# A change to a kernel

A Trainium2 kernel in Tile for eight cores. Each change is traced through the code before it is run; then its result is given, and at the end why.

## The inputs

From the reference program:

~~~python
kernel_name = 'mk_seq_postln_d1_jaxref_r4_46268c'
~~~

The reference program's inputs, by name, type and shape, before any split over the cores:

~~~text
L0_attn_x: bfloat16 [1, 4096, 256]
L0_attn_W_attn: bfloat16 [256, 768]
L0_attn_b_attn: bfloat16 [768]
L0_attn_W_proj: bfloat16 [256, 256]
L0_attn_b_proj: bfloat16 [256]
L0_ffn_w1_w: bfloat16 [1024, 256]
L0_ffn_w1_s: bfloat16 [1024]
L0_ffn_w2_w: bfloat16 [1024, 256]
L0_ffn_w2_s: bfloat16 [1024]
L0_ffn_h1_w: bfloat16 [1024, 1024]
L0_ffn_h1_s: bfloat16 [1024]
L0_ffn_h2_w: bfloat16 [1024, 1024]
L0_ffn_h2_s: bfloat16 [1024]
L0_ffn_w3_w: bfloat16 [256, 1024]
L0_ffn_w3_s: bfloat16 [256]
~~~

## The kernel

This version passes the check below.

~~~python
import ml_dtypes
import numpy as np
import concourse.bass as bass
import concourse.tile as tile
from concourse import mybir
BF = mybir.dt.bfloat16
F32 = mybir.dt.float32
ACT = mybir.ActivationFunctionType
ALU = mybir.AluOpType
T, C, H, D, HID = 4096, 256, 16, 16, 1024
NR = 8
NEG = -30000.0
def input_shard_spec() -> dict[str, tuple]:
    return {}
def _consts():
    mask = np.zeros((NR, 128, 16))
    p = np.arange(128)[:, None]
    for r in range(NR):
        mask[r] = np.where(p > 8 * np.arange(16)[None, :] + r, 0.0, 1.0)
    j = np.arange(512)
    i0 = 8 * np.arange(512)
    augk = np.zeros((128, 4, 512))
    augq = np.zeros((128, 4, 512))
    kc = np.zeros((128, 8, 4))
    qc = np.zeros((NR, 128, 4))
    for g in range(4):
        for s in range(4):
            slope = 2.0 ** -(4 * g + s + 1)
            b = 32 * s + 16
            augk[b, g] = slope * ((j >> 4) << 4)
            kc[b, :, g] = slope * 512 * np.arange(8)
            augk[b + 1, g] = slope * (j & 15)
            augk[b + 2 : b + 4, g] = 1
            augq[b : b + 2, g] = 1
            augq[b + 2, g] = -slope * ((i0 >> 4) << 4)
            augq[b + 3, g] = -slope * (i0 & 15)
            qc[:, b + 3, g] = -slope * np.arange(NR)
    f32 = dict(kc=kc.astype(np.float32), qc=qc.astype(np.float32))
    bf = dict(ident=np.eye(128), mask=mask, augk=augk, augq=augq)
    bf = {k: np.asarray(v, dtype=np.float32).astype(ml_dtypes.bfloat16) for k, v in bf.items()}
    return bf | f32
WIN = [None] * 16
def _head_banks(c, h):
    w = WIN[h]
    items = []
    for kb in range(8 * c + 8):
        a = max(0, 16 * (kb - 8 * c))
        b = 128 if w is None else min(128, 16 * (kb - 8 * c) + 16 + w // 8)
        if b > a:
            items.append((kb, a, b))
    wide = [x for x in items if x[0] < 8 * c]
    diag = {kb - 8 * c: (kb, a, b) for kb, a, b in items if kb >= 8 * c}
    order = (0, 1, 7, 2, 6, 3, 5, 4) if w is None else range(8)
    banks, cur, n = [], [], 0
    for kb, a, b in wide + [diag[t] for t in order]:
        if n + b - a > 512:
            banks.append((h, cur, n))
            cur, n = [], 0
        cur.append((kb, a, b, n))
        n += b - a
    banks.append((h, cur, n))
    return [(h, segs, n, [o for kb, a, b, o in segs if kb >= 8 * c]) for h, segs, n in banks]
def _runs(offs):
    offs = sorted(offs)
    runs = []
    while offs:
        best = [offs[0]]
        for o in offs[1:]:
            st = o - offs[0]
            r = [offs[0]]
            while r[-1] + st in offs:
                r.append(r[-1] + st)
            if len(r) > len(best):
                best = r
        runs.append((best[0], best[1] - best[0] if len(best) > 1 else 16, len(best)))
        offs = [o for o in offs if o not in best]
    return runs
def _tiles(c, g):
    per = [_head_banks(c, 4 * g + s) for s in range(4)]
    order = []
    for k in range(max(map(len, per))):
        for s in range(4):
            if k < len(per[s]):
                order.append(per[s][k])
    order.sort(key=lambda b: -b[2])
    return [order[i : i + 2] for i in range(0, len(order), 2)]
def kernel(tc: tile.TileContext, ins: dict, outs: list) -> None:
    nc = tc.nc
    def bass_strided(p, bi, nb, o, st, ct):
        if o + st * ct <= 512:
            v = p[:, bi : bi + nb, o : o + st * ct]
            return v.rearrange("p b (k s) -> p b k s", s=st)[:, :, :, 0:16]
        lo = 512 - st * ct
        v = p[:, bi : bi + nb, lo:512]
        return v.rearrange("p b (k s) -> p b k s", s=st)[:, :, :, o - lo : o - lo + 16]
    x = ins["L0_attn_x"]
    out = outs[0]
    cst = {k: nc.inline_tensor(v, name="cst_" + k) for k, v in _consts().items()}
    with (
        tc.tile_pool(name="per", bufs=1) as per,
        tc.tile_pool(name="rot", bufs=2) as rot,
        tc.tile_pool(name="small", bufs=4) as small,
        tc.tile_pool(name="pp", bufs=6) as ppool,
        tc.tile_pool(name="sps", bufs=3, space=bass.MemoryType.PSUM) as sps,
        tc.tile_pool(name="bgps", bufs=1, space=bass.MemoryType.PSUM) as bgps,
        tc.tile_pool(name="accps", bufs=1, space=bass.MemoryType.PSUM) as accps,
    ):
        ident = per.tile([128, 128], BF, name="ident")
        mask = per.tile([128, 16], BF, name="mask")
        augk = per.tile([128, 4, 512], BF, name="augk")
        augq = per.tile([128, 4, 512], BF, name="augq")
        qct = per.tile([128, 4], F32, name="qct")
        kc = per.tile([128, 8, 4], F32, name="kc")
        qc = per.tile([128, 4], F32, name="qc")
        bcol = per.tile([128, 12], BF, name="bcol")
        bprow = per.tile([1, 256], BF, name="bprow")
        cprow = per.tile([1, 256], BF, name="cprow")
        wa = per.tile([128, 2, 768], BF, name="wa")
        wq = per.tile([128, 2, 16, 32], BF, name="wq")
        wk = per.tile([128, 2, 16, 32], BF, name="wk")
        wp = per.tile([128, 4, 256], BF, name="wp")
        xown = per.tile([128, 4, 256], BF, name="xown")
        xownT = per.tile([128, 2, 512], BF, name="xownT")
        KT = per.tile([128, 4, T], BF, name="KT")
        QT = per.tile([128, 4, 512], BF, name="QT")
        V = per.tile([128, 32, 16, 18], BF, name="V")
        yT = per.tile([128, 4, 512], BF, name="yT")
        z32 = per.tile([128, 4, 256], F32, name="z32")
        zT = per.tile([128, 2, 512], BF, name="zT")
        w1T = per.tile([128, 2, HID], BF, name="w1T")
        w2T = per.tile([128, 2, HID], BF, name="w2T")
        h1T = per.tile([128, 8, HID], BF, name="h1T")
        h2T = per.tile([128, 8, HID], BF, name="h2T")
        w3T = per.tile([128, 8, C], BF, name="w3T")
        ws = per.tile([128, 4, 8], BF, name="ws")
        wsf = per.tile([128, 3, 8], F32, name="wsf")
        s3b = per.tile([128, 256], BF, name="s3b")
        res = per.tile([128, 4, 256], BF, name="res")
        mhalf = per.tile([128, 1], F32, name="mhalf")
        pid = nc.sync.partition_id()
        xs = x.rearrange("o t c -> (o t) c")
        xTs = {}
        def load_xT(sc):
            xTs[sc] = rot.tile([128, 2, 512], BF, name="xT", tag="xT", bufs=4)
            nc.sync.dma_start_transpose(out=xTs[sc][:], in_=xs[512 * sc : 512 * sc + 512, :])
        acc = accps.tile([128, 128], F32, name="acc")
        zt = per.tile([128, 512], BF, name="zt")
        nc.vector.memset(zt[:], 0.0)
        nc.vector.memset(acc[:], 0.0)
        def warm(k):
            ps = bgps.tile([128, 512], F32, name="bgw", tag="bg")
            for _ in range(k):
                nc.tensor.matmul(ps[:], lhsT=zt[:, 0:128], rhs=zt[:], start=True, stop=True, skip_group_check=True)
        wattn = ins["L0_attn_W_attn"]
        battn = ins["L0_attn_b_attn"]
        bview = battn.rearrange("(t g s d) -> s d (t g)", t=3, g=4, s=4)
        wsrc = wattn.rearrange("(k p) n -> p k n", p=128)
        load_xT(0)
        load_xT(1)
        xownr = x.rearrange("o (q r) c -> (o r) q c", r=8)
        nc.scalar.dma_start(out=wa[:, :, 256:512], in_=wsrc[:, :, 256:512])
        nc.scalar.dma_start(out=augk[:, 0:1], in_=cst["augk"][:, 0:1, :])
        nc.scalar.dma_start(out=kc[:], in_=cst["kc"][:, :, :])
        nc.scalar.dma_start(out=wa[:, :, 0:256], in_=wsrc[:, :, 0:256])
        pid = nc.sync.partition_id()
        nc.sync.dma_start_transpose(out=xownT[:], in_=xownr[bass.ds(pid, 1)].rearrange("o q c -> (o q) c"))
        nc.vector.memset(bcol[:], 0.0)
        for s in range(4):
            nc.scalar.dma_start(out=bcol[32 * s : 32 * s + 16, :], in_=bview[s])
        nc.scalar.dma_start(out=augq[:, 0:1], in_=cst["augq"][:, 0:1, :])
        nc.sync.dma_start(out=qct[:], in_=cst["qc"][bass.ds(pid, 1)].rearrange("o p c -> (o p) c"))
        nc.sync.dma_start(out=mask[:], in_=cst["mask"][bass.ds(pid, 1)].rearrange("o p c -> (o p) c"))
        nc.scalar.dma_start(out=wa[:, :, 512:768], in_=wsrc[:, :, 512:768])
        nc.scalar.dma_start(out=augk[:, 1:4], in_=cst["augk"][:, 1:4, :])
        nc.scalar.dma_start(out=augq[:, 1:4], in_=cst["augq"][:, 1:4, :])
        load_xT(2)
        load_xT(3)
        nc.scalar.dma_start(out=ident[:], in_=cst["ident"][:, :])
        xr = x.rearrange("o (b u r) c -> (o r) u b c", b=4, u=128, r=8)
        nc.sync.dma_start(out=xown[:], in_=xr[bass.ds(pid, 1)].rearrange("o u b c -> (o u) b c"))
        nc.vector.memset(wk[:], 0.0)
        nc.vector.memset(wq[:], 0.0)
        nc.vector.memset(mhalf[:], -0.5)
        wav = wa[:].rearrange("p k (t h d) -> p k t h d", t=3, d=16)
        for k in range(2):
            nc.vector.tensor_copy(wk[:, k, :, 0:16], wav[:, k, 1])
        for k in range(2):
            nc.vector.tensor_scalar(out=wq[:, k, :, 0:16], in0=wav[:, k, 0], scalar1=0.25, scalar2=None, op0=ALU.mult)
        nc.vector.scalar_tensor_tensor(out=qc[:], in0=bcol[:, 0:4], scalar=0.25, in1=qct[:], op0=ALU.mult, op1=ALU.add)
        nc.gpsimd.memset(V[:, 0:8, :, 16:17], 1.0)
        nc.gpsimd.memset(wp[:], 0.0)
        nc.gpsimd.memset(V[:, 8:32, :, 16:17], 1.0)
        wproj = ins["L0_attn_W_proj"].rearrange("(g s d) n -> s d g n", g=4, s=4)
        for s in range(4):
            nc.gpsimd.dma_start(out=wp[32 * s : 32 * s + 16], in_=wproj[s])
        nc.gpsimd.dma_start(out=bprow[:], in_=ins["L0_attn_b_proj"].rearrange("(o n) -> o n", o=1))
        for q, nm in enumerate(("w1", "w2", "h1", "h2")):
            nc.gpsimd.dma_start(out=ws[:, q, :], in_=ins["L0_ffn_%s_s" % nm].rearrange("(t p) -> p t", p=128))
        nc.gpsimd.dma_start(
            out=s3b[:], in_=ins["L0_ffn_w3_s"].rearrange("(o n) -> o n", o=1).to_broadcast([128, 256])
        )
        for sc in range(4, 8):
            load_xT(sc)
        for nm, dst in (("w1", w1T), ("w2", w2T), ("h1", h1T), ("h2", h2T), ("w3", w3T)):
            wsrc = ins["L0_ffn_%s_w" % nm]
            rows = wsrc.shape[0]
            st = 512 if rows > 512 else rows
            for q in range(0, rows, st):
                nc.sync.dma_start_transpose(out=dst[:, :, q : q + st], in_=wsrc[q : q + st, :])
        wkv = wk[:].rearrange("p k h d -> p k (h d)")
        wqv = wq[:].rearrange("p k h d -> p k (h d)")
        def k_evac(sc, g, ps):
            nc.vector.scalar_tensor_tensor(
                out=KT[:, g, 512 * sc : 512 * sc + 512], in0=ps, scalar=kc[:, sc, g : g + 1],
                in1=augk[:, g, :], op0=ALU.add, op1=ALU.add,
            )
        def u_K2(ch, g):
            def f():
                ps = sps.tile([128, 2, 512], F32, name="sc", tag="sc")
                for q in range(2):
                    for k in range(2):
                        nc.tensor.matmul(
                            ps[:, q, :], lhsT=wkv[:, k, 128 * g : 128 * g + 128], rhs=xTs[2 * ch + q][:, k, :],
                            start=(k == 0), stop=(k == 1),
                        )
                for q in range(2):
                    k_evac(2 * ch + q, g, ps[:, q, :])
            return 0.86, f, None
        def u_K(sc, g):
            def f():
                ps = bgps.tile([128, 512], F32, name="bg", tag="bg")
                for k in range(2):
                    nc.tensor.matmul(
                        ps[:], lhsT=wkv[:, k, 128 * g : 128 * g + 128], rhs=xTs[sc][:, k, :], start=(k == 0), stop=(k == 1)
                    )
                k_evac(sc, g, ps[:])
            return 0.45, f, None
        def u_V(sc):
            def f():
                ps = sps.tile([128, 4, 256], F32, name="scv", tag="sc")
                for b in range(4):
                    for k in range(2):
                        nc.tensor.matmul(
                            ps[:, b, :], lhsT=xTs[sc][:, k, 128 * b : 128 * b + 128], rhs=wa[:, k, 512:768],
                            start=(k == 0), stop=(k == 1),
                        )
                nc.scalar.copy(out=V[:, 4 * sc : 4 * sc + 4, :, 0:16], in_=ps[:].rearrange("p b (h d) -> p b h d", d=16))
            return 0.86, f, None
        def u_V1(sc, hf):
            def f():
                ps = bgps.tile([128, 2, 256], F32, name="bgv", tag="bg")
                for b in range(2):
                    for k in range(2):
                        nc.tensor.matmul(
                            ps[:, b, :], lhsT=xTs[sc][:, k, 256 * hf + 128 * b : 256 * hf + 128 * b + 128],
                            rhs=wa[:, k, 512:768], start=(k == 0), stop=(k == 1),
                        )
                kb = 4 * sc + 2 * hf
                nc.vector.tensor_copy(V[:, kb : kb + 2, :, 0:16], ps[:].rearrange("p b (h d) -> p b h d", d=16))
            return 0.45, f, None
        def u_Q(g):
            def f():
                ps = bgps.tile([128, 512], F32, name="bg", tag="bg")
                for k in range(2):
                    nc.tensor.matmul(
                        ps[:], lhsT=wqv[:, k, 128 * g : 128 * g + 128], rhs=xownT[:, k, :], start=(k == 0), stop=(k == 1)
                    )
                nc.vector.scalar_tensor_tensor(
                    out=QT[:, g, :], in0=ps[:], scalar=qc[:, g : g + 1], in1=augq[:, g, :], op0=ALU.add, op1=ALU.add
                )
            return 0.45, f, None
        def u_consts():
            ps = bgps.tile([128, 256], F32, name="psk", tag="bg")
            for g in range(4):
                nc.tensor.matmul(ps[0:1, :], lhsT=bcol[:, 8 + g : 9 + g], rhs=wp[:, g, :], start=(g == 0), stop=(g == 3))
            nc.vector.tensor_tensor(out=cprow[:], in0=ps[0:1, :], in1=bprow[:], op=ALU.add)
            nc.gpsimd.dma_start(out=wp[16:17, 0, :], in_=cprow[:])
            nc.vector.tensor_scalar(out=s1h[:], in0=ws[:, 0, :], scalar1=0.5, scalar2=None, op0=ALU.mult)
            nc.vector.tensor_copy(wsf[:], ws[:, 1:4, :])
        def u_w3():
            for k in range(8):
                nc.vector.tensor_tensor(out=w3T[:, k, :], in0=w3T[:, k, :], in1=s3b[:], op=ALU.mult)
        s1h = per.tile([128, 8], F32, name="s1h")
        def layernorm_stats(r):
            st = small.tile([128, 6], F32, name="st")
            mv = small.tile([128, 2], F32, name="mv")
            ve = small.tile([128, 1], F32, name="ve")
            rstd = small.tile([128, 1], F32, name="rstd")
            nc.vector.bn_stats(st[:], r)
            nc.vector.bn_aggr(mv[:], st[:])
            nc.vector.tensor_scalar(out=ve[:], in0=mv[:, 1:2], scalar1=1e-5, scalar2=None, op0=ALU.add)
            nc.gpsimd.tensor_tensor(out=rstd[:], in0=ve[:], in1=mhalf[:], op=ALU.pow)
            return mv, rstd
        def u_proj(c):
            def f():
                ps = bgps.tile([128, 256], F32, name="psk", tag="bg")
                for g in range(4):
                    nc.tensor.matmul(
                        ps[:], lhsT=yT[:, g, 128 * c : 128 * c + 128], rhs=wp[:, g, :], start=(g == 0), stop=(g == 3)
                    )
                r = rot.tile([128, 256], F32, name="r1", tag="r1")
                nc.vector.tensor_tensor(out=r[:], in0=ps[:], in1=xown[:, c, :], op=ALU.add)
                mv, rstd = layernorm_stats(r[:])
                nc.vector.tensor_scalar(
                    out=z32[:, c, :], in0=r[:], scalar1=mv[:, 0:1], scalar2=rstd[:, 0:1], op0=ALU.subtract, op1=ALU.mult
                )
                zb = rot.tile([128, 256], BF, name="zb", tag="zb")
                nc.vector.tensor_copy(zb[:], z32[:, c, :])
                zbs[c] = zb
            return 0.45, f, None
        zbs = {}
        def u_zT(c):
            def f():
                ps = bgps.tile([128, 2, 128], BF, name="psx", tag="bg")
                for k in range(2):
                    nc.tensor.transpose(ps[:, k, :], zbs[c][:, 128 * k : 128 * k + 128], ident[:])
                nc.vector.tensor_copy(zT[:, :, 128 * c : 128 * c + 128], ps[:])
            return 0.2, f, None
        def ffn_units(t0, n, tailmode):
            hb = rot.tile([128, 8, 256], BF, name="hb", tag="fb", bufs=3)
            g1 = rot.tile([128, 8, 256], BF, name="g1", tag="fb", bufs=3)
            g2 = rot.tile([128, 8, 256], BF, name="g2", tag="fb", bufs=3)
            pre = rot.tile([128, 8, 256], F32, name="pre", tag="wn_h", bufs=1)
            per_bank = 512 // n
            gates = [[10**6] for _ in range(4)]
            units = []
            def do(dt, f):
                if tailmode:
                    f()
                else:
                    later.append((step[0] + dt, f))
            def fps():
                return sps.tile([128, 512], F32, name="psk", tag="sc")
            def group(w, src, kn, o0, evac, gate):
                box = []
                us = []
                allm = [(o, k) for o in range(per_bank) for k in range(kn)]
                for i in range(0, len(allm), 8):
                    def f(i=i):
                        if i == 0:
                            box.append(bgps.tile([128, per_bank, n], F32, name="psk", tag="bg"))
                        for o, k in allm[i : i + 8]:
                            nc.tensor.matmul(
                                box[0][:, o, :], lhsT=w[:, k, 128 * (o0 + o) : 128 * (o0 + o) + 128], rhs=src(k),
                                start=(k == 0), stop=(k == kn - 1),
                            )
                        if i + 8 >= len(allm):
                            evac(box[0][:])
                    us.append((len(allm[i : i + 8]) * n / 1950.0, f, gate if i == 0 else None))
                return us
            def bc(v, o0):
                return v[:, o0 : o0 + per_bank].unsqueeze(2).to_broadcast([128, per_bank, n])
            def sl(t, o0):
                return t[:, o0 : o0 + per_bank, :n]
            def ua1(o0):
                def evac(ps):
                    th = rot.tile([128, 512], F32, name="th", tag="th")
                    tv = th[:].rearrange("p (o n) -> p o n", o=per_bank)
                    pr = sl(pre, o0)
                    nc.vector.tensor_tensor(out=pr, in0=ps, in1=bc(s1h, o0), op=ALU.mult)
                    def fin():
                        nc.vector.scalar_tensor_tensor(out=pr, in0=tv, scalar=1.0, in1=pr, op0=ALU.add, op1=ALU.mult)
                        nc.gpsimd.tensor_tensor(out=pr, in0=pr, in1=bc(wsf[:, 0, :], o0), op=ALU.mult)
                        if o0 + per_bank == 8:
                            gates[0][0] = step[0] + 1
                    do(1, lambda: nc.scalar.activation(tv, pr, ACT.Tanh))
                    do(2, fin)
                return group(w1T, lambda k: zT[:, k, t0 : t0 + n], 2, o0, evac, None)
            def ua2(o0):
                def evac(ps):
                    nc.vector.tensor_tensor(out=sl(hb, o0), in0=ps, in1=sl(pre, o0), op=ALU.mult)
                    if o0 + per_bank == 8:
                        gates[1][0] = step[0] + 1
                return group(w2T, lambda k: zT[:, k, t0 : t0 + n], 2, o0, evac, gates[0])
            def ub(li, w, src, dst, o0):
                def evac(ps):
                    nc.vector.tensor_tensor(out=sl(pre, o0), in0=ps, in1=bc(wsf[:, li, :], o0), op=ALU.mult)
                    if o0 + per_bank == 8:
                        do(1, lambda: gelu(li, dst))
                return group(w, lambda k: src[:, k, :n], 8, o0, evac, gates[li])
            def gelu(li, dst):
                nc.scalar.activation(dst[:, :, :n], pre[:, :, :n], ACT.Gelu)
                gates[li + 1][0] = step[0] + 2
            def ua_tail(o):
                def f():
                    ps = sps.tile([128, 2, 512], F32, name="sc", tag="sc")
                    for q, w in ((0, w1T), (1, w2T)):
                        for k in range(2):
                            nc.tensor.matmul(
                                ps[:, q, 0:n], lhsT=w[:, k, 128 * o : 128 * o + 128], rhs=zT[:, k, t0 : t0 + n],
                                start=(k == 0), stop=(k == 1),
                            )
                    th = rot.tile([128, 512], F32, name="th", tag="th")
                    nc.scalar.activation(th[:, :n], ps[:, 0, 0:n], ACT.Tanh, scale=s1h[:, o : o + 1])
                    nc.vector.tensor_scalar(
                        out=pre[:, o, :n], in0=ps[:, 0, 0:n], scalar1=s1h[:, o : o + 1], scalar2=wsf[:, 0, o : o + 1],
                        op0=ALU.mult, op1=ALU.mult,
                    )
                    nc.vector.scalar_tensor_tensor(
                        out=pre[:, o, :n], in0=th[:, :n], scalar=1.0, in1=pre[:, o, :n], op0=ALU.add, op1=ALU.mult
                    )
                    nc.vector.tensor_tensor(out=hb[:, o, :n], in0=pre[:, o, :n], in1=ps[:, 1, 0:n], op=ALU.mult)
                return 0.3, f, None
            def ub_tail(li, w, src, dst, o):
                def f():
                    ps = fps()
                    for k in range(8):
                        nc.tensor.matmul(
                            ps[:, 0:n], lhsT=w[:, k, 128 * o : 128 * o + 128], rhs=src[:, k, :n], start=(k == 0), stop=(k == 7)
                        )
                    nc.scalar.activation(dst[:, o, :n], ps[:, 0:n], ACT.Gelu, scale=wsf[:, li, o : o + 1])
                return 0.45, f, None
            def uc(c):
                def f():
                    ps = bgps.tile([128, 256], F32, name="psk", tag="bg")
                    lo = 128 * c - t0
                    for k in range(8):
                        nc.tensor.matmul(ps[:], lhsT=g2[:, k, lo : lo + 128], rhs=w3T[:, k, :], start=(k == 0), stop=(k == 7))
                    r = rot.tile([128, 256], F32, name="r1", tag="r1")
                    nc.vector.tensor_tensor(out=r[:], in0=ps[:], in1=z32[:, c, :], op=ALU.add)
                    mv, rstd = layernorm_stats(r[:])
                    def fin():
                        nc.vector.tensor_scalar(
                            out=res[:, c, :], in0=r[:], scalar1=mv[:, 0:1], scalar2=rstd[:, 0:1],
                            op0=ALU.subtract, op1=ALU.mult,
                        )
                    do(1, fin)
                return 1.05, f, None if tailmode else gates[3]
            if tailmode:
                units += [ua_tail(o) for o in range(8)]
                units += [ub_tail(1, h1T, hb, g1, o) for o in range(8)]
                units += [ub_tail(2, h2T, g1, g2, o) for o in range(8)]
            else:
                for o in range(0, 8, per_bank):
                    units += ua1(o)
                for o in range(0, 8, per_bank):
                    units += ua2(o)
                for li, w, src, dst in ((1, h1T, hb, g1), (2, h2T, g1, g2)):
                    for o in range(0, 8, per_bank):
                        units += ub(li, w, src, dst, o)
            units += [uc(c) for c in range(t0 // 128, (t0 + n) // 128)]
            return units
        def kv_units(ch):
            us = []
            for sc in (2 * ch, 2 * ch + 1):
                us += [u_V1(sc, 0), u_V1(sc, 1)] + [u_K(sc, g) for g in range(4)]
            return us
        seq = []
        for c in range(4):
            for g in range(4):
                ts = _tiles(c, g)
                for i, t in enumerate(ts):
                    seq.append((c, g, t, i == 0, i == len(ts) - 1))
        pt = {}
        spend = {}
        accs = {}
        def qk(*idx):
            mms = []
            for i in idx:
                c, g, banks, _, _ = seq[i]
                ps = sps.tile([128, 2, 512], F32, name="sc", tag="sc")
                spend[i] = ps
                for bi, (h, segs, n, _) in enumerate(banks):
                    mms.append([(32 * (h % 4), c, g, ps, bi, seg) for seg in segs])
            for k in range(max(map(len, mms))):
                for m in mms:
                    if k < len(m):
                        s, c, g, ps, bi, (kb, a, b, off) = m[k]
                        nc.tensor.matmul(
                            ps[:, bi, off : off + b - a], lhsT=KT[s : s + 32, g, 128 * kb : 128 * kb + 128],
                            rhs=QT[s : s + 32, g, 128 * c + a : 128 * c + b], start=True, stop=True,
                            tile_position=(s, 0), skip_group_check=True,
                        )
            for i in idx:
                ex(i)
        def ex(i):
            c, g, banks, _, _ = seq[i]
            ps = spend.pop(i)
            p = ppool.tile([128, 2, 512], BF, name="p", tag="p")
            n0 = banks[0][2]
            n1 = banks[1][2] if len(banks) > 1 else 0
            if n0 == n1:
                nc.scalar.activation(p[:, :, 0:n0], ps[:, :, 0:n0], ACT.Exp)
            elif n0 == 512 and n1:
                pf, sf = p[:].rearrange("p b n -> p (b n)"), ps[:].rearrange("p b n -> p (b n)")
                nc.scalar.activation(pf[:, 0 : n0 + n1], sf[:, 0 : n0 + n1], ACT.Exp)
            else:
                nc.scalar.activation(p[:, 0, 0:n0], ps[:, 0, 0:n0], ACT.Exp)
                if n1:
                    nc.scalar.activation(p[:, 1, 0:n1], ps[:, 1, 0:n1], ACT.Exp)
            same = len(banks) > 1 and banks[0][3] == banks[1][3]
            for bi in (0,) if same else range(len(banks)):
                nb = 2 if same else 1
                for o, st, ct in _runs(banks[bi][3]):
                    m = mask[:].unsqueeze(1).unsqueeze(1).to_broadcast([128, nb, ct, 16])
                    pv_ = p[:, bi : bi + nb, o : o + 16] if ct == 1 else None
                    if ct == 1:
                        pv_ = p[:, bi : bi + nb, o : o + 16].unsqueeze(2)
                    else:
                        pv_ = bass_strided(p, bi, nb, o, st, ct)
                    nc.gpsimd.tensor_tensor(out=pv_, in0=pv_, in1=m, op=ALU.mult)
            pt[i] = p
        def pv(idx, fill):
            groups = []
            for i in idx:
                c, g, banks, first, last = seq[i]
                p = pt.pop(i)
                strips = {b[0] % 4 for b in banks}
                mms = [[(h, c, g, p, bi, seg) for seg in segs] for bi, (h, segs, n, _) in enumerate(banks)]
                if groups and (groups[-1][0] == g or not (groups[-1][1] & strips)):
                    groups[-1][2].extend(mms)
                else:
                    groups.append([g, strips, mms])
            order = []
            for _, _, mms in groups:
                order += [m[k] for k in range(max(map(len, mms))) for m in mms if k < len(m)]
            for h, c, g, p, bi, (kb, a, b, off) in order:
                s = 32 * (h % 4)
                nc.tensor.matmul(
                    acc[s : s + 17, a:b], lhsT=V[:, kb, h, 0:17], rhs=p[:, bi, off : off + b - a],
                    start=(c, h) not in started, stop=True, tile_position=(0, s), skip_group_check=True,
                )
                started.add((c, h))
            if not seq[idx[-1]][4]:
                for _ in range(fill):
                    nc.tensor.matmul(
                        acc[:], lhsT=zt[:, 0:128], rhs=zt[:, 0:128], start=False, stop=True, skip_group_check=True
                    )
            for i in idx:
                c, g, banks, first, last = seq[i]
                if last:
                    norm(c, g)
        def norm(c, g):
            ysb = rot.tile([128, 128], F32, name="ysb", tag="ysb")
            nc.vector.tensor_copy(ysb[:], acc[:])
            den = rot.tile([128, 128], F32, name="den", tag="den")
            nc.vector.stream_shuffle(den[:], ysb[:], [16] * 32)
            rec = rot.tile([128, 128], F32, name="rec", tag="rec")
            nc.vector.reciprocal(rec[:], den[:])
            nc.vector.tensor_tensor(out=yT[:, g, 128 * c : 128 * c + 128], in0=ysb[:], in1=rec[:], op=ALU.mult)
            if g == 3:
                urgent.append([step[0] + 3, 0.45, u_proj(c)[1]])
                urgent.append([step[0] + 6, 0.2, u_zT(c)[1]])
                urgent.sort(key=lambda u: u[0])
                if c in (1, 2):
                    later.append((step[0] + 7, lambda: bg.extend(ffn_units(*((0, 256) if c == 1 else (256, 128)), False))))
        step = [0]
        urgent = []
        started = set()
        bg = []
        kvq = []
        later = []
        engines = {mybir.EngineType.PE, mybir.EngineType.Activation, mybir.EngineType.DVE, mybir.EngineType.Pool}
        with tc.manual_schedule(engines=engines):
            n = len(seq)
            def start_chunk(c):
                if c == 0:
                    for g in range(4):
                        kvq.append(u_K2(1, g))
                    kvq.extend([u_V(2), u_V(3)])
                elif c < 3:
                    kvq.extend(kv_units(c + 1))
                if c == 1:
                    urgent.append([step[0] + 2, 0.3, u_consts])
                if c == 2:
                    later.append((step[0] + 2, u_w3))
            warm(10)
            u_K2(0, 0)[1]()
            u_Q(0)[1]()
            qk(0)
            u_K2(0, 1)[1]()
            u_V(0)[1]()
            qk(1)
            u_V(1)[1]()
            qk(2)
            u_Q(1)[1]()
            early = {2: [u_K2(0, 2), u_Q(2)], 3: [u_K2(0, 3), u_Q(3)]}
            cur_chunk = 0
            start_chunk(0)
            LAG = 4
            def run_later():
                for e in [e for e in later if e[0] <= step[0]]:
                    later.remove(e)
                    e[1]()
            def pop_bg(budget):
                while urgent and urgent[0][0] <= step[0]:
                    budget -= urgent[0][1]
                    urgent.pop(0)[2]()
                    return budget
                q = kvq if kvq else bg
                if q and budget > 0.2 and (q[0][2] is None or q[0][2][0] <= step[0]):
                    cst_, f, _ = q.pop(0)
                    f()
                    budget -= cst_
                return budget
            def flush():
                while bg or later:
                    run_later()
                    while bg and (bg[0][2] is None or bg[0][2][0] <= step[0]):
                        bg.pop(0)[1]()
                    step[0] += 1
            def next_qk(q):
                nonlocal cur_chunk
                qs = [i for i in (q, q + 1) if 3 <= i < n]
                for i in qs:
                    if seq[i][0] != cur_chunk:
                        while kvq:
                            kvq.pop(0)[1]()
                        cur_chunk = seq[i][0]
                        start_chunk(cur_chunk)
                    if seq[i][0] == 0 and i + 2 < n:
                        for u in early.pop(seq[i + 2][1], ()):
                            u[1]()
                if qs:
                    qk(*qs)
            pvn = 0
            for j in range(0, n + 2 * LAG, 2):
                step[0] += 1
                left = len([i for i in range(j + 2, n) if seq[i][0] == cur_chunk])
                steps = max(1, (left + 1) // 2)
                leftall = max(1, (n - j) // 2 + 1)
                budget = max(sum(u[0] for u in kvq) / steps, min(1.1, sum(u[0] for u in kvq + bg) / leftall * 1.3))
                if not kvq:
                    budget = max(budget, 0.6)
                run_later()
                next_qk(j + 1)
                b0 = budget
                budget = pop_bg(budget)
                used = b0 - budget
                idx = []
                while pvn < n and pvn <= j - LAG + 3 and len(idx) < 3:
                    idx.append(pvn)
                    pvn += 1
                    if seq[pvn - 1][4]:
                        break
                if budget > 0.6:
                    budget = pop_bg(budget)
                if idx:
                    pv(idx, 4 if used > 0.3 and bg and budget > 0.2 else max(0, 8 - int(used / 0.06)))
                budget = pop_bg(budget)
            for u in urgent:
                u[2]()
            flush()
            early_all = rot.tile([128, 8, 768], BF, name="early_all", tag="e1", bufs=1)
            late_all = rot.tile([128, 8, 256], BF, name="late_all", tag="e2", bufs=1)
            ov = out.rearrange("o (b u r) c -> u (o b) r c", b=4, u=128, r=8)
            with tc.collective(replica_groups=[list(range(8))], shared_outs=[early_all[:], late_all[:]], sems=2) as cc:
                cc.remote_dma_broadcast_einops(
                    early_all[:], res[:, 0:3].rearrange("p b c -> p (b c)"), remote_sem=cc.sems[0],
                    repeat="R p f -> S p R f",
                )
                for u in ffn_units(384, 128, True):
                    u[1]()
                cc.remote_dma_broadcast_einops(
                    late_all[:], res[:, 3], remote_sem=cc.sems[1], repeat="R p f -> S p R f"
                )
                cc.wait_inc(cc.sems[0], 16, acquire=[early_all[:]])
                cc.wait_inc(cc.sems[1], 16, acquire=[late_all[:]])
            for b in range(3):
                (nc.sync if b % 2 else nc.scalar).dma_start(out=ov[:, b], in_=early_all[:, :, 256 * b : 256 * b + 256])
            nc.sync.dma_start(out=ov[:, 3], in_=late_all[:])
~~~

## The check

Each version is built for the chip and then run in the instruction-level simulator with its race detector on. The run must end, and the outputs must be finite and agree with the reference within bounds. A version can fail by a data race, a semaphore race, a deadlock, NaN or inf, wrong values, a read of memory that it has not written, or a refusal by the build. The simulator fills memory that was never written with NaN and refuses most reads of bytes that still belong to an earlier tile. Tile gives a tile its slot at its first write; tiles of one tag take their slots in the order in which the code first writes them, while other ready work may be reordered; a deadlock over slots is found when the kernel is built.

## Change 1, to the kernel above

~~~diff
--- before.py
+++ after.py
@@ -1,3 +1,4 @@
+import contextlib
 import ml_dtypes
 import numpy as np
 import concourse.bass as bass
@@ -9,7 +10,7 @@
 ALU = mybir.AluOpType
 T, C, H, D, HID = 4096, 256, 16, 16, 1024
 NR = 8
-NEG = -30000.0
+BOUND2 = 390.0
 def input_shard_spec() -> dict[str, tuple]:
     return {}
 def _consts():
@@ -35,8 +36,17 @@
             augq[b + 2, g] = -slope * ((i0 >> 4) << 4)
             augq[b + 3, g] = -slope * (i0 & 15)
             qc[:, b + 3, g] = -slope * np.arange(NR)
-    f32 = dict(kc=kc.astype(np.float32), qc=qc.astype(np.float32))
-    bf = dict(ident=np.eye(128), mask=mask, augk=augk, augq=augq)
+    sel = np.zeros((128, 4, 128))
+    qone = np.zeros((128, 4))
+    for s in range(4):
+        qone[32 * s + 16 : 32 * s + 18] = 1
+        for g in range(4):
+            sel[32 * s : 32 * s + 16, g, 32 * g + s] = 1
+    f32 = dict(
+        kc=kc.astype(np.float32), qc=qc.astype(np.float32), qone=qone.astype(np.float32),
+        keyidx=np.arange(4096, dtype=np.float32)[None], rowidx=np.arange(128, dtype=np.float32)[:, None],
+    )
+    bf = dict(ident=np.eye(128), mask=mask, augk=augk, augq=augq, sel=sel)
     bf = {k: np.asarray(v, dtype=np.float32).astype(ml_dtypes.bfloat16) for k, v in bf.items()}
     return bf | f32
 WIN = [None] * 16
@@ -96,15 +106,8 @@
     x = ins["L0_attn_x"]
     out = outs[0]
     cst = {k: nc.inline_tensor(v, name="cst_" + k) for k, v in _consts().items()}
-    with (
-        tc.tile_pool(name="per", bufs=1) as per,
-        tc.tile_pool(name="rot", bufs=2) as rot,
-        tc.tile_pool(name="small", bufs=4) as small,
-        tc.tile_pool(name="pp", bufs=6) as ppool,
-        tc.tile_pool(name="sps", bufs=3, space=bass.MemoryType.PSUM) as sps,
-        tc.tile_pool(name="bgps", bufs=1, space=bass.MemoryType.PSUM) as bgps,
-        tc.tile_pool(name="accps", bufs=1, space=bass.MemoryType.PSUM) as accps,
-    ):
+    with tc.tile_pool(name="per", bufs=1) as per:
+        main = contextlib.ExitStack()
         ident = per.tile([128, 128], BF, name="ident")
         mask = per.tile([128, 16], BF, name="mask")
         augk = per.tile([128, 4, 512], BF, name="augk")
@@ -135,10 +138,31 @@
         ws = per.tile([128, 4, 8], BF, name="ws")
         wsf = per.tile([128, 3, 8], F32, name="wsf")
         s3b = per.tile([128, 256], BF, name="s3b")
-        res = per.tile([128, 4, 256], BF, name="res")
+        res_e = per.tile([128, 770], BF, name="res_e")
+        res_l = per.tile([128, 256], BF, name="res_l")
+        sel = per.tile([128, 4, 128], BF, name="sel")
+        nmx = per.tile([128, 10], F32, name="nmx")
+        def res_of(c):
+            return res_l[:] if c == 3 else res_e[:, 256 * c : 256 * c + 256]
         mhalf = per.tile([128, 1], F32, name="mhalf")
+        onec = per.tile([128, 1], BF, name="onec")
+        bad = per.tile([1, 1], mybir.dt.int32, name="bad")
+        nc.vector.memset(onec[:], 1.0)
         pid = nc.sync.partition_id()
         xs = x.rearrange("o t c -> (o t) c")
+        def open_pools(stack, p_bufs):
+            return [
+                stack.enter_context(p)
+                for p in (
+                    tc.tile_pool(name="rot", bufs=2),
+                    tc.tile_pool(name="small", bufs=4),
+                    tc.tile_pool(name="pp", bufs=p_bufs),
+                    tc.tile_pool(name="sps", bufs=3, space=bass.MemoryType.PSUM),
+                    tc.tile_pool(name="bgps", bufs=1, space=bass.MemoryType.PSUM),
+                    tc.tile_pool(name="accps", bufs=1, space=bass.MemoryType.PSUM),
+                )
+            ]
+        rot, small, ppool, sps, bgps, accps = open_pools(main, 6)
         xTs = {}
         def load_xT(sc):
             xTs[sc] = rot.tile([128, 2, 512], BF, name="xT", tag="xT", bufs=4)
@@ -176,6 +200,7 @@
         load_xT(2)
         load_xT(3)
         nc.scalar.dma_start(out=ident[:], in_=cst["ident"][:, :])
+        nc.scalar.dma_start(out=sel[:], in_=cst["sel"][:, :, :])
         xr = x.rearrange("o (b u r) c -> (o r) u b c", b=4, u=128, r=8)
         nc.sync.dma_start(out=xown[:], in_=xr[bass.ds(pid, 1)].rearrange("o u b c -> (o u) b c"))
         nc.vector.memset(wk[:], 0.0)
@@ -269,6 +294,39 @@
                     out=QT[:, g, :], in0=ps[:], scalar=qc[:, g : g + 1], in1=augq[:, g, :], op0=ALU.add, op1=ALU.add
                 )
             return 0.45, f, None
+        def u_norm(col, src, n):
+            box = []
+            us = []
+            for gp in range(2):
+                def f(gp=gp):
+                    if gp == 0:
+                        box.append(bgps.tile([128, 512], F32, name="bg", tag="bg"))
+                    sq = rot.tile([128, 2, 512], BF, name="sq", tag="sq", bufs=1)
+                    v = src[:, 2 * gp : 2 * gp + 2, :]
+                    nc.vector.tensor_tensor(out=sq[:], in0=v, in1=v, op=ALU.mult)
+                    def mm():
+                        for q in range(2):
+                            g = 2 * gp + q
+                            nc.tensor.matmul(
+                                box[0][:], lhsT=sel[:, g, :], rhs=sq[:, q, :], start=(g == 0), stop=(g == 3)
+                            )
+                        if gp == 1:
+                            nc.vector.tensor_reduce(
+                                out=nmx[:, col : col + 1], in_=box[0][:], axis=mybir.AxisListType.X, op=ALU.max
+                            )
+                    pend.append(mm)
+                def f2(gp=gp):
+                    pend.pop(0)()
+                us.append((0.05, f, None))
+                us.append((0.53, f2, None))
+            return us
+        pend = []
+        def u_verdict():
+            km = small.tile([128, 1], F32, name="km")
+            nc.vector.tensor_reduce(out=km[:], in_=nmx[:, 0:8], axis=mybir.AxisListType.X, op=ALU.max)
+            nc.vector.tensor_tensor(out=km[:], in0=km[:], in1=nmx[:, 8:9], op=ALU.mult)
+            nc.vector.tensor_scalar(out=res_e[:, 768:769], in0=km[:], scalar1=BOUND2, scalar2=None, op0=ALU.is_le)
+            nc.vector.tensor_copy(res_e[:, 769:770], res_e[:, 768:769])
         def u_consts():
             ps = bgps.tile([128, 256], F32, name="psk", tag="bg")
             for g in range(4):
@@ -421,7 +479,7 @@
                     mv, rstd = layernorm_stats(r[:])
                     def fin():
                         nc.vector.tensor_scalar(
-                            out=res[:, c, :], in0=r[:], scalar1=mv[:, 0:1], scalar2=rstd[:, 0:1],
+                            out=res_of(c), in0=r[:], scalar1=mv[:, 0:1], scalar2=rstd[:, 0:1],
                             op0=ALU.subtract, op1=ALU.mult,
                         )
                     do(1, fin)
@@ -564,6 +622,14 @@
                     urgent.append([step[0] + 2, 0.3, u_consts])
                 if c == 2:
                     later.append((step[0] + 2, u_w3))
+                if c == 1:
+                    bg.extend(u_norm(8, QT[:], 512))
+                    for sc in range(4):
+                        bg.extend(u_norm(sc, KT[:, :, 512 * sc : 512 * sc + 512], 512))
+                if c == 3:
+                    for sc in range(4, 8):
+                        bg.extend(u_norm(sc, KT[:, :, 512 * sc : 512 * sc + 512], 512))
+                    bg.append((0.0, u_verdict, None))
             warm(10)
             u_K2(0, 0)[1]()
             u_Q(0)[1]()
@@ -641,21 +707,139 @@
             for u in urgent:
                 u[2]()
             flush()
-            early_all = rot.tile([128, 8, 768], BF, name="early_all", tag="e1", bufs=1)
+            early_all = rot.tile([128, 8, 770], BF, name="early_all", tag="e1", bufs=1)
             late_all = rot.tile([128, 8, 256], BF, name="late_all", tag="e2", bufs=1)
             ov = out.rearrange("o (b u r) c -> u (o b) r c", b=4, u=128, r=8)
             with tc.collective(replica_groups=[list(range(8))], shared_outs=[early_all[:], late_all[:]], sems=2) as cc:
                 cc.remote_dma_broadcast_einops(
-                    early_all[:], res[:, 0:3].rearrange("p b c -> p (b c)"), remote_sem=cc.sems[0],
-                    repeat="R p f -> S p R f",
+                    early_all[:], res_e[:], remote_sem=cc.sems[0], repeat="R p f -> S p R f"
                 )
                 for u in ffn_units(384, 128, True):
                     u[1]()
                 cc.remote_dma_broadcast_einops(
-                    late_all[:], res[:, 3], remote_sem=cc.sems[1], repeat="R p f -> S p R f"
+                    late_all[:], res_l[:], remote_sem=cc.sems[1], repeat="R p f -> S p R f"
                 )
                 cc.wait_inc(cc.sems[0], 16, acquire=[early_all[:]])
                 cc.wait_inc(cc.sems[1], 16, acquire=[late_all[:]])
             for b in range(3):
-                (nc.sync if b % 2 else nc.scalar).dma_start(out=ov[:, b], in_=early_all[:, :, 256 * b : 256 * b + 256])
+                nc.sync.dma_start(out=ov[:, b], in_=early_all[:, :, 256 * b : 256 * b + 256])
             nc.sync.dma_start(out=ov[:, 3], in_=late_all[:])
+            cnt = bgps.tile([128, 8], F32, name="cnt", tag="bg")
+            nc.tensor.matmul(cnt[0:1, :], lhsT=onec[:], rhs=early_all[:, :, 768], start=True, stop=True)
+            tot = small.tile([1, 1], F32, name="tot")
+            nc.vector.tensor_reduce(out=tot[:], in_=cnt[0:1, :], axis=mybir.AxisListType.X, op=ALU.add)
+            nc.vector.tensor_scalar(out=bad[:], in0=tot[:], scalar1=1023.5, scalar2=None, op0=ALU.is_lt)
+        main.close()
+        def guarded():
+            nonlocal rot, small, ppool, sps, bgps, accps
+            with contextlib.ExitStack() as stack:
+                rot, small, ppool, sps, bgps, accps = open_pools(stack, 1)
+                S = ppool.tile([128, 4096], F32, name="S")
+                M = ppool.tile([128, 4096], BF, name="M")
+                P = ppool.tile([128, 4096], BF, name="P")
+                qp = ppool.tile([128, 1], F32, name="qp")
+                qcg = ppool.tile([128, 4], F32, name="qcg")
+                bv = ppool.tile([128, 256], BF, name="bv")
+                bpb = ppool.tile([128, 256], BF, name="bpb")
+                wpn = ppool.tile([128, 2, 256], BF, name="wpn")
+                Y = ppool.tile([128, 256], F32, name="Y")
+                nc.sync.dma_start(out=qp[:], in_=cst["rowidx"][:, :])
+                nc.sync.dma_start(out=qcg[:], in_=cst["qone"][:, :])
+                nc.sync.dma_start(
+                    out=bv[:], in_=battn[512:768].rearrange("(o n) -> o n", o=1).to_broadcast([128, 256])
+                )
+                nc.sync.dma_start(
+                    out=bpb[:], in_=ins["L0_attn_b_proj"].rearrange("(o n) -> o n", o=1).to_broadcast([128, 256])
+                )
+                nc.sync.dma_start(out=wpn[:], in_=ins["L0_attn_W_proj"].rearrange("(k p) n -> p k n", p=128))
+                nc.vector.scalar_tensor_tensor(
+                    out=qcg[:], in0=bcol[:, 0:4], scalar=0.25, in1=qcg[:], op0=ALU.mult, op1=ALU.add
+                )
+                def transposed(dst, src):
+                    ps = bgps.tile([128, 2, 128], BF, name="psx", tag="bg")
+                    for k in range(2):
+                        nc.tensor.transpose(ps[:, k, :], src[:, 128 * k : 128 * k + 128], ident[:])
+                    nc.vector.tensor_copy(dst, ps[:])
+                orows = out.rearrange("o t c -> (o t) c")
+                with tc.For_i(0, 32, 1) as qb:
+                    rows = bass.ds(qb * 128, 128)
+                    xq = rot.tile([128, 256], BF, name="xq", tag="xq")
+                    nc.sync.dma_start(out=xq[:], in_=xs[rows, :])
+                    xqT = rot.tile([128, 2, 128], BF, name="xqT", tag="xqT")
+                    transposed(xqT[:], xq)
+                    ps = sps.tile([128, 4, 128], F32, name="sq4", tag="sc")
+                    for g in range(4):
+                        for k in range(2):
+                            nc.tensor.matmul(
+                                ps[:, g, :], lhsT=wqv[:, k, 128 * g : 128 * g + 128], rhs=xqT[:, k, :],
+                                start=(k == 0), stop=(k == 1),
+                            )
+                    qT = rot.tile([128, 4, 128], BF, name="qT", tag="qT")
+                    nc.vector.tensor_tensor(
+                        out=qT[:], in0=ps[:], in1=qcg[:].unsqueeze(2).to_broadcast([128, 4, 128]), op=ALU.add
+                    )
+                    nc.sync.dma_start(out=S[:], in_=cst["keyidx"][:, :].to_broadcast([128, 4096]))
+                    nc.vector.tensor_scalar(
+                        out=M[:], in0=S[:], scalar1=qp[:, 0:1], scalar2=-1e30, op0=ALU.is_gt, op1=ALU.mult
+                    )
+                    nc.vector.tensor_scalar(out=qp[:], in0=qp[:], scalar1=128.0, scalar2=None, op0=ALU.add)
+                    for h in range(16):
+                        g, b = h // 4, 32 * (h % 4)
+                        for j in range(4):
+                            ps = sps.tile([128, 2, 512], F32, name="sc", tag="sc")
+                            for q in range(2):
+                                nc.tensor.matmul(
+                                    ps[:, q, :], lhsT=qT[b : b + 32, g, :],
+                                    rhs=KT[b : b + 32, g, 1024 * j + 512 * q : 1024 * j + 512 * q + 512],
+                                    start=True, stop=True, tile_position=(b, 0),
+                                )
+                            cols = slice(1024 * j, 1024 * j + 1024)
+                            nc.vector.tensor_tensor(
+                                out=S[:, cols], in0=ps[:].rearrange("p b n -> p (b n)"), in1=M[:, cols], op=ALU.add
+                            )
+                        mx = small.tile([128, 1], F32, name="mx")
+                        nc.vector.tensor_reduce(out=mx[:], in_=S[:], axis=mybir.AxisListType.X, op=ALU.max)
+                        nc.vector.tensor_scalar(out=mx[:], in0=mx[:], scalar1=-1.0, scalar2=None, op0=ALU.mult)
+                        nc.scalar.activation(P[:], S[:], ACT.Exp, bias=mx[:, 0:1])
+                        ya = accps.tile([128, 32], F32, name="ya", tag="ya")
+                        for k8 in range(4):
+                            tp = sps.tile([128, 8, 128], BF, name="tp", tag="sc")
+                            pT = rot.tile([128, 8, 128], BF, name="pT", tag="pT")
+                            for k in range(8):
+                                kb = 8 * k8 + k
+                                nc.tensor.transpose(tp[:, k, :], P[:, 128 * kb : 128 * kb + 128], ident[:])
+                            nc.vector.tensor_copy(pT[:], tp[:])
+                            for k in range(8):
+                                kb = 8 * k8 + k
+                                nc.tensor.matmul(
+                                    ya[:, 0:17], lhsT=pT[:, k, :], rhs=V[:, kb, h, 0:17], start=(kb == 0), stop=(kb == 31)
+                                )
+                        rc = small.tile([128, 1], F32, name="rc")
+                        nc.vector.reciprocal(rc[:], ya[:, 16:17])
+                        nc.vector.tensor_scalar(
+                            out=Y[:, 16 * h : 16 * h + 16], in0=ya[:, 0:16], scalar1=rc[:, 0:1], scalar2=None, op0=ALU.mult
+                        )
+                    yb = rot.tile([128, 256], BF, name="yb", tag="yb")
+                    nc.vector.tensor_tensor(out=yb[:], in0=Y[:], in1=bv[:], op=ALU.add)
+                    ybT = rot.tile([128, 2, 128], BF, name="ybT", tag="xqT")
+                    transposed(ybT[:], yb)
+                    ps = bgps.tile([128, 256], F32, name="psk", tag="bg")
+                    for k in range(2):
+                        nc.tensor.matmul(ps[:], lhsT=ybT[:, k, :], rhs=wpn[:, k, :], start=(k == 0), stop=(k == 1))
+                    r = rot.tile([128, 256], F32, name="r1", tag="r1")
+                    nc.vector.tensor_tensor(out=r[:], in0=ps[:], in1=xq[:], op=ALU.add)
+                    nc.vector.tensor_tensor(out=r[:], in0=r[:], in1=bpb[:], op=ALU.add)
+                    mv, rstd = layernorm_stats(r[:])
+                    nc.vector.tensor_scalar(
+                        out=z32[:, 0, :], in0=r[:], scalar1=mv[:, 0:1], scalar2=rstd[:, 0:1],
+                        op0=ALU.subtract, op1=ALU.mult,
+                    )
+                    zb = rot.tile([128, 256], BF, name="zb", tag="zb")
+                    nc.vector.tensor_copy(zb[:], z32[:, 0, :])
+                    transposed(zT[:, :, 0:128], zb)
+                    for u in ffn_units(0, 128, True):
+                        u[1]()
+                    nc.sync.dma_start(out=orows[rows, :], in_=res_of(0))
+        unsafe = nc.values_load(bad[0:1, 0:1], min_val=0, max_val=1)
+        with tc.If(unsafe != 0):
+            guarded()
~~~

### Trace

1. Hunks in diff order.
 - `NEG` becomes `BOUND2`; new constants are `sel`, `qone`, `keyidx` and `rowidx`.
 - Pools other than `per` move into `open_pools` on an `ExitStack`.
 - `res` splits into `res_e` [128,770] and `res_l`; `sel`, `nmx`, `onec` and `bad` are new.
 - `u_norm` adds SBUF tag `sq` (bufs=1) and takes a PSUM tile of tag `bg` (bufs=1). `u_verdict` writes columns 768 and 769 of `res_e`.
 - `start_chunk` puts `u_norm` units on `bg` at c==1 and c==3.
 - The collective carries 770 columns. All output stores go to `nc.sync`. A matmul counts the flags into `bad`.
 - `guarded()` is a dynamic loop under `tc.If`, with pools reopened.

2. SBUF, main phase, in bytes per partition padded to 32.
 - `ident` through `cprow`: 9728. `wa`, `wq`, `wk`, `wp`, `xown`, `xownT`: 13312. `KT` 32768, `QT` 4096, `V` 18432, `yT` 4096, `z32` 4096, `zT` 2048. Running sum 88576.
 - FFN weights 8192+32768+4096 give 133632. `ws`, `wsf`, `s3b`: 672. `res_e` 1568, `res_l` 512, `sel` 1024, `nmx` 64, three small tiles 96, `zt` 1024, `s1h` 32. `per` is 138624.
 - `rot` is 8192+2048+1024+12288+8192+4096+3072+2048+12320+4096 = 57376. `small` is 768 and `pp` 12288.
 - The total is 209056. The Trainium skill's SBUF page leaves about 208 KiB, so about 3,800 remain.

3. SBUF, guarded phase. `rot` is xq 1024, xqT 1024, qT 2048, pT 4096, yb 1024, r1 2048, zb 1024, fb 12288, pre 8192, th 4096 = 36864. `pp` with bufs=1 is 16384+8192+8192+32+32+512+512+1024+1024 = 35904. With `small` 768 and `per` 138624 the total is 212160, a little under that figure. It fits narrowly; bytes reserved elsewhere are not shown. PSUM is 3 slots of 2 banks, plus 1, plus 1: 8 banks.

4. New operands. `nmx[:, col]` takes a DVE max over one PSUM bank; columns 0 to 8 are all written before `u_verdict` provided the units run in order. `onec` is memset before use. `res_e` is filled by `fin` for c=0..2 and by `u_verdict`. The nested functions see the new pools through `nonlocal`. These close.

5. `u_norm` spreads one PSUM tile over four units. Unit 1 squares a half; unit 2 writes g=0,1 into `box[0]`; unit 3 squares again; unit 4 writes g=2,3 and then runs `tensor_reduce`. `box[0]` therefore holds the only `bg` slot from unit 2 until unit 4's reduce. Can another `bg` tile be first written between units 2 and 4? `pop_bg` serves `urgent` first, and `q = kvq if kvq else bg` puts `kvq` ahead. `u_K`, `u_V1`, `u_proj`, `u_zT` and `u_consts` all use tag `bg`. The answer depends on the static schedule, so the loop is run by hand.

6. Tile counts. A head in chunk c has 2c full banks, then a 512 bank and a 64 bank. That gives 4, 8, 12 and 16 tiles per group, so `seq` indices are 0–15, 16–47, 48–95 and 96–159. Step s has j=2(s-1). `next_qk(j+1)` reaches index 16 at j=14 (step 8), 48 at j=46 (step 24) and 96 at j=94 (step 48).

7. Chunk 0. `kvq` starts with six 0.86 units. Budgets are 0.737, 0.717, 0.688, 0.645, 0.573 and 0.43, one pop each, so it is empty after step 6. At step 8 the budget is 0.6 and `start_chunk(1)` adds 12 `kvq` units of 0.45 and 20 norm units. One `kvq` unit pops; 11 remain.

8. Chunk 1, with `steps` falling from 15 at step 9.
 - Step 9: 4.95/15 = 0.33, pop, 10 left. `norm(0,3)` runs here (pv of 14 and 15) and sets urgents at 12 and 15.
 - Step 10: `u_consts` takes 0.3 of 0.321; no `kvq` pop.
 - Step 11: pop, 9. Step 12: `u_proj(0)`. Steps 13 and 14: pops, 7. Step 15: `u_zT(0)`, leaving 0.15.
 - Steps 16 to 22: budgets 0.394, 0.386, 0.375, 0.36, 0.3375, 0.3, 0.225. Each is above 0.2, so seven pops, 0 left. The alternative budget term stays near 0.13 to 0.2 and does not win.

9. Step 23, j=44. `kvq` is empty, so `budget = max(budget, 0.6)` gives 0.6. The first `pop_bg` takes norm unit 1 (0.05), leaving 0.55. `if budget > 0.6` is false. After `pv`, the last `pop_bg(0.55)` takes unit 2 (0.53): `box[0]` gets matmuls g=0 (start) and g=1. Units 3 and 4 of column 8 stay queued.

10. Step 24, j=46. `next_qk(47)` covers indices 47 and 48; the second switches chunk. `start_chunk(2)` runs `kvq.extend(kv_units(c + 1))`, twelve units. The next `pop_bg` sees a non-empty `kvq` and runs `u_V1(6, 0)`, whose `bgps.tile([128, 2, 256], F32, name="bgv", tag="bg")` is first written by a PE matmul. The only slot still belongs to `box[0]`.

11. Could PE go round it? `tc.manual_schedule(engines=engines)` names PE and DVE, so traced order stands there. The `u_V1` matmul needs `box[0]` released; release needs the reduce, which needs matmuls g=2,3, which PE meets only after all twelve `kvq` units. DVE likewise meets the second `sq` multiply after the `u_V1` copy. The skill's PSUM page has matmuls starting and completing in program order. Nothing lets the later matmul pass the blocked one, so the wait closes on itself.

12. Might the existing two-unit groups show this is tolerated? `ub` also splits a bank over two units, but its units enter `bg` at step 32 or later and reach that split only after the `ua` units. That is a different point in the schedule and does not open the slot at step 24.

13. Remaining places, briefly. In `guarded`, `bg` tiles finish before the next one begins, and `tp` is evacuated before the next k8 needs more than three `sc` slots. The 770-column shapes match on both sides.

14. Ranking. The slot cycle is fixed by static arithmetic, independent of data, and is met while the kernel is built. The narrow SBUF total of step 3 is only a possibility. The forecast is a deadlock over the single `bg` slot, between the half-filled `box[0]` of `u_norm(8, ...)` and the first `u_V1` of chunk 2.

Verdict before the run: it deadlocks (chance of passing: 5 in 100).

### Result

The version deadlocked.

~~~text
concourse.bass_interp.DeadlockException: Deadlock detected!
Tile bgv_1457 (needed by I-1458, InstMatmult from kernel.py::279) is waiting for a slot of tag 'bg' of pool 'bgps' (bufs=1); all of that tag's slots are held by bg_1411.
If the tiles on a line above must be live at the same time, raise bufs= for their tag or give some of them another tag.
Core 0, ins I-1459, InstMatmult from kernel.py::279 deadlocked waiting for instruction I-1458, InstMatmult from kernel.py::279 to start in instruction I-1459
Core 0, ins I-1460, InstMatmult from kernel.py::279 deadlocked waiting for instruction I-1459, InstMatmult from kernel.py::279 to start in instruction I-1460
Core 0, ins I-1462, InstTensorCopy from kernel.py::284 deadlocked waiting for instruction I-1459, InstMatmult from kernel.py::279 to complete in instruction I-1462
Core 0, ins I-1462, InstTensorCopy from kernel.py::284 deadlocked waiting for instruction I-1461, InstMatmult from kernel.py::279 to complete in instruction I-1462
Core 0, ins I-1463, InstMatmult from kernel.py::577 deadlocked waiting for instruction I-1461, InstMatmult from kernel.py::279 to start in instruction I-1463
Core 0, ins I-1464, InstMatmult from kernel.py::577 deadlocked waiting for instruction I-1463, InstMatmult from kernel.py::577 to start in instruction I-1464
Core 0, ins I-1465, InstMatmult from kernel.py::577 deadlocked waiting for instruction I-1464, InstMatmult from kernel.py::577 to start in instruction I-1465
Core 0, ins I-1465, InstMatmult from kernel.py::577 deadlocked waiting for instruction I-1463, InstMatmult from /opt
~~~

## Trying a fix

Steps 9 to 11 found this: bg_1411 is `box[0]` of `u_norm(8, ...)`, and bgv_1457, needed by I-1458, is the tile of `u_V1(6, 0)`. One repair is to finish an open bank before any other `bg` user; `group` in `ffn_units` has the same exposure.

~~~diff
--- before.py
+++ after.py
@@ -302,4 +302,5 @@
                     if gp == 0:
                         box.append(bgps.tile([128, 512], F32, name="bg", tag="bg"))
+                        held.append(0)
                     sq = rot.tile([128, 2, 512], BF, name="sq", tag="sq", bufs=1)
                     v = src[:, 2 * gp : 2 * gp + 2, :]
@@ -315,4 +316,5 @@
                                 out=nmx[:, col : col + 1], in_=box[0][:], axis=mybir.AxisListType.X, op=ALU.max
                             )
+                            held.clear()
                     pend.append(mm)
                 def f2(gp=gp):
@@ -322,4 +324,8 @@
             return us
         pend = []
+        held = []
+        def free_bank():
+            while held:
+                bg.pop(0)[1]()
         def u_verdict():
             km = small.tile([128, 1], F32, name="km")
@@ -398,4 +404,5 @@
                         if i == 0:
                             box.append(bgps.tile([128, per_bank, n], F32, name="psk", tag="bg"))
+                            held.append(0)
                         for o, k in allm[i : i + 8]:
                             nc.tensor.matmul(
@@ -405,4 +412,5 @@
                         if i + 8 >= len(allm):
                             evac(box[0][:])
+                            held.clear()
                     us.append((len(allm[i : i + 8]) * n / 1950.0, f, gate if i == 0 else None))
                 return us
@@ -652,7 +660,8 @@
                 while urgent and urgent[0][0] <= step[0]:
                     budget -= urgent[0][1]
+                    free_bank()
                     urgent.pop(0)[2]()
                     return budget
-                q = kvq if kvq else bg
+                q = kvq if kvq and not held else bg
                 if q and budget > 0.2 and (q[0][2] is None or q[0][2][0] <= step[0]):
                     cst_, f, _ = q.pop(0)
@@ -671,4 +680,5 @@
                 for i in qs:
                     if seq[i][0] != cur_chunk:
+                        free_bank()
                         while kvq:
                             kvq.pop(0)[1]()
@@ -705,4 +715,5 @@
                     pv(idx, 4 if used > 0.3 and bg and budget > 0.2 else max(0, 8 - int(used / 0.06)))
                 budget = pop_bg(budget)
+            free_bank()
             for u in urgent:
                 u[2]()
~~~

While a bank is open, the head of `bg` is its ungated continuation, so it is finished before `kvq` or `urgent` can take the single `bg` slot. No tile is added, and the SBUF totals stay as traced. Some background work moves earlier within the order. The remaining risk is a fault in the code that the deadlock hid: the guarded phase, or the dynamic branch. Those are unproven, so passing is likely but not certain. Chance of passing: 72 in 100.

The patched version passed the check.

The run confirms that finishing an open bank before other `bg` work removes the deadlock; the patched version was not run on a chip. It cures the fault and keeps the whole change. `held` is already set in unit 1, before the bank is written, so slightly more order is kept than needed, and `kvq` units can no longer come between the four units of one `u_norm` column. The hunks in `group` were not tested alone, and the pass does not show that `guarded()` was entered.

## Why change 1 failed

The rule comes from the code and the message: `manual_schedule` keeps PE's written order, so a matmul that waits for a slot is never passed by the later matmuls that would free it. With PE's order so kept, a tile of a `bufs=1` tag may therefore span queued units that each write it with matmuls only if no matmul that first writes another tile of the tag comes between them. Before the change `bg` held only `ffn_units` work, and every `kvq` or `urgent` unit used its bank within one call. The split banks of `group` had no guard of their own; only the schedule kept `urgent` from blocking there.

On a chip. The build stops while the instructions are being ordered, so no program exists and nothing reaches a chip.

The trace in hindsight. The forecast was right, by the real cause. Steps 5 to 11 decided it, and their tile counts, budgets and steps 23 and 24 recount correctly.

Step 12 is partly false: "`ub` also splits a bank over two units". That holds for n=256 (16 matmuls); the second call has n=128, `per_bank` 4 and 32 matmuls, so four units. Its `kvq` side is harmless, since `start_chunk(3)` refills nothing. An `urgent` unit could still have come between; the passing kernel's run shows only that none blocked there.

The patched version answers the doubt of step 3: it changes no tile size or pool, and it builds, so both SBUF phases fit.

To carry over. When a change spreads one tile of a `bufs=1` tag over several queued units, run the queue's priorities and budgets by hand to see whether another unit of that tag can be written between its first write and its last read.
